# A change to a kernel

A Trainium2 kernel in Tile. Each change is traced through the code before it is run; then its result is given, and at the end why.

## The inputs

From the reference program:

~~~python
kernel_name = 'mk_conv_attn_hybrid_d2_conv_nhwc128_0ae400'
~~~

The reference program's inputs, by name, type and shape:

~~~text
x: float32 [4, 64, 64, 128]
L0_conv_in_proj_w: float32 [512, 128]
L0_conv_conv_w: float32 [256, 4]
L0_conv_conv_b: float32 [256]
L0_conv_x_proj_w: float32 [40, 256]
L0_conv_dt_proj_w: float32 [256, 8]
L0_conv_dt_proj_b: float32 [256]
L0_conv_A_log: float32 [256, 16]
L0_conv_D: float32 [256]
L0_conv_conv_w_b: float32 [256, 4]
L0_conv_conv_b_b: float32 [256]
L0_conv_x_proj_w_b: float32 [40, 256]
L0_conv_dt_proj_w_b: float32 [256, 8]
L0_conv_dt_proj_b_b: float32 [256]
L0_conv_A_log_b: float32 [256, 16]
L0_conv_D_b: float32 [256]
L0_conv_conv_w_s: float32 [256, 4]
L0_conv_conv_b_s: float32 [256]
L0_conv_x_proj_w_s: float32 [40, 256]
L0_conv_dt_proj_w_s: float32 [256, 8]
L0_conv_dt_proj_b_s: float32 [256]
L0_conv_A_log_s: float32 [256, 16]
L0_conv_D_s: float32 [256]
L0_conv_out_proj_w: float32 [128, 256]
L1_attn_rx_theta: float32 [8]
L1_attn_ry_theta: float32 [8]
L1_attn_w_comb: float32 [128, 128]
L1_attn_b_comb: float32 [128]
L1_attn_w1: float32 [512, 8]
L1_attn_b1: float32 [512]
L1_attn_w2: float32 [128, 512]
L1_attn_b2: float32 [128]
L1_attn_g1: float32 [128]
L1_attn_beta1: float32 [128]
L1_attn_g2: float32 [128]
L1_attn_beta2: float32 [128]
L1_ffn_gate_w: float32 [64, 128]
L1_ffn_gate_b: float32 [64]
L1_ffn_weight1: float32 [64, 129, 512]
L1_ffn_weight2: float32 [64, 513, 128]
~~~

## The kernel

This version passes the check below. Parts that the changes do not touch are left out, as marked.

~~~python
from contextlib import ExitStack
from itertools import chain
import math
import numpy as np
import concourse.bacc as bacc
import concourse.bass as bass
import concourse.tile as tile
from concourse import bass_utils, mybir
from concourse.masks import make_identity
F32 = mybir.dt.float32
AF = mybir.ActivationFunctionType
ALU = mybir.AluOpType
PSUM = bass.MemoryType.PSUM
P = 128
C = 128
L = 4096
NT = L // P
DI = 256
NS = 16
R = 8
SLICES = 16
BANKS = 5
ORDERS = {0: (0, 1, 2), 1: (1, 2, 0)}
T = 1024
NC = L // T
# ... lines 26 to 28 left out
H, D, FFN = 16, 8, 512
VW = 9
VJ = 60
QB = 512
# ... lines 33 to 37 left out
E = 64
TOP = 8
GE = 4
# ... lines 41 to 67 left out
PE = "pe"
# ... lines 69 to 71 left out
    more = True
# ... lines 73 to 85 left out
def turned(nc, a, turns, bias=None):
    if bias:
        nc.scalar.activation(turns, a, AF.Identity, scale=1.0 / (2.0 * math.pi), bias=bias[0])
        nc.scalar.activation(turns, turns, AF.Identity, bias=bias[1])
    else:
        nc.vector.tensor_scalar(turns, a, 1.0 / (2.0 * math.pi), ROUND, ALU.mult, ALU.add)
        nc.vector.tensor_scalar_sub(turns, turns, ROUND)
    nc.vector.scalar_tensor_tensor(a, turns, -TWO_PI_HI, a, ALU.mult, ALU.add)
    nc.vector.scalar_tensor_tensor(a, turns, -TWO_PI_LO, a, ALU.mult, ALU.add)
    if bias:
        nc.scalar.activation(a, a, AF.Abs)
    else:
        nc.vector.scalar_tensor_tensor(a, a, -1.0, a, ALU.mult, ALU.max)
# ... lines 99 to 104 left out
        return self.pool.tile([P, 512], F32, tag="bank", name=name)
# ... lines 106 to 112 left out
def scan_weights(nc, const, load, load_ps, ident, in_proj_w, out_proj_w, dirs):
# ... lines 114 to 117 left out
    ps = load_ps.tile([P, 512], F32, tag="ps", name="ps_in")
# ... lines 119 to 123 left out
    ps = load_ps.tile([P, 512], F32, tag="ps", name="ps_out")
# ... lines 125 to 128 left out
    for i, d in enumerate(dirs):
# ... lines 130 to 135 left out
            ps = load_ps.tile([P, 512], F32, tag="ps", name=f"ps_x{i}_{m}")
# ... lines 137 to 146 left out
        ps = load_ps.tile([P, 512], F32, tag="ps", name=f"ps_dt{i}")
# ... lines 148 to 153 left out
        w["D"] = const["all"].tile([P, DI // 32], F32, name=f"D{i}")
# ... lines 155 to 160 left out
            ps = load_ps.tile([P, 512], F32, tag="ps", name=f"ps_cv{i}_{k}")
            for m in range(2):
                cut = load.tile([P, C], F32, tag="cut", name=f"cut{i}_{k}_{m}")
# ... lines 164 to 175 left out
    while 0 not in inputs.normed:
# ... lines 177 to 183 left out
class Inputs:
    def __init__(self, tc, ctx, x, w_z, ws, cols, dram, ident):
        nc = self.nc = tc.nc
        self.x, self.w_z, self.ws, self.cols, self.dram, self.ident = x, w_z, ws, cols, dram, ident
        const = ctx.enter_context(tc.tile_pool(name="i_const", bufs=1))
        self.big = ctx.enter_context(tc.tile_pool(name="i_big", bufs=1))
        self.piece = ctx.enter_context(tc.tile_pool(name="i_piece", bufs=1))
        self.small = ctx.enter_context(tc.tile_pool(name="i_small", bufs=2))
        self.ps = ctx.enter_context(tc.tile_pool(name="i_ps", bufs=BANKS, space=PSUM))
        group = const.tile([P, 32, 4], F32, name="group")
        nc.gpsimd.memset(group, 0.25)
        nc.gpsimd.affine_select(
            out=group, in_=group, compare_op=ALU.is_ge, fill=0.0,
            base=0, pattern=[[-4, 32], [0, 4]], channel_multiplier=1,
        )
        nc.gpsimd.affine_select(
            out=group, in_=group, compare_op=ALU.is_ge, fill=0.0,
            base=3, pattern=[[4, 32], [0, 4]], channel_multiplier=-1,
# ... lines 202 to 204 left out
        self.held = 0
# ... lines 206 to 214 left out
    def pieces(self, images):
        for b in images:
            self.sz[b] = self.dram.tile([DI, L], F32, name=f"d_sz_{b}")
            yield self.norm(b)
            for turn, order in enumerate(orders(b)):
                if order == 2:
                    yield self.slices(b)
                for c in range(NC):
                    yield self.of_chunk(b, order, c)
                    third, at = divmod(turn * NC + c, 3)
# ... lines 225 to 241 left out
        for _ in range(6 if b else 1):
# ... lines 243 to 265 left out
        ps = yield from self.bank(f"gm_{b}")
# ... lines 267 to 273 left out
        ps = yield from self.bank(f"gv_{b}")
# ... lines 275 to 284 left out
    def slices(self, b):
# ... lines 286 to 288 left out
        to = xs[:, 3:].rearrange("p (j i) -> p j i", i=SLICES)
# ... lines 290 to 295 left out
    def gate(self, b, g):
# ... lines 297 to 299 left out
        for m in range(2):
            for i in range(2):
                at = 3 + g * T + i * 512
# ... lines 303 to 315 left out
    def of_chunk(self, b, order, c):
        while b not in self.normed or (order == 2 and b not in self.sliced):
            yield WAIT
        src = self.sliced[b] if order == 2 else self.normed[b]
        nc, w, key = self.nc, self.ws[order], f"{b}_{order}_{c}"
# ... lines 321 to 328 left out
        def reads(k, g):
            at = c * T + g * 512
# ... lines 331 to 351 left out
        for g, cut in enumerate(halves):
# ... lines 353 to 362 left out
        for m in range(2):
            for g, cut in enumerate(halves):
                at = 32 * (2 * m + g)
# ... lines 366 to 390 left out
class Scans:
    AHEAD = 2
    def __init__(self, tc, ctx, ws, ident, bank, dram):
        nc = self.nc = tc.nc
        self.ws, self.bank, self.dram = ws, bank, dram
        const = ctx.enter_context(tc.tile_pool(name="s_const", side="right", bufs=1))
        self.rows = ctx.enter_context(tc.tile_pool(name="s_rows", side="right", bufs=2))
        self.deep = ctx.enter_context(tc.tile_pool(name="s_deep", side="right", bufs=3))
        self.small = ctx.enter_context(tc.tile_pool(name="s_small", side="right", bufs=2))
# ... lines 400 to 407 left out
        self.sums, self.steps, self.stored, self.did = {}, {}, {}, set()
    def of_image(self, b, made, alone=False):
        nc = self.nc
        self.steps[b] = self.stored[b] = 0
        for order in range(1, 3):
# ... lines 413 to 416 left out
        spread, ends, tiles, stores = {}, {}, {}, []
# ... lines 418 to 431 left out
        def load(s):
# ... lines 433 to 437 left out
            at = 8 * (4 * k + j)
# ... lines 439 to 457 left out
        def inputs(s):
# ... lines 459 to 462 left out
            elif j % 2 == 0:
                tiles["du", s] = self.deep.tile([P, T], F32, tag="dB", bufs=3, name=f"dB_{b}_{s}")
            nc.vector.tensor_mul(tiles["du", s], du, spread[order, c, "B", j % 2])
        def step(s):
            order, c, k, j = steps[s]
            at = 4 * k + j
            dA, dB = tiles.pop(("delta", s)), tiles["du", s]
            tag = "dA" if alone and j % 2 else "h"
            h = self.deep.tile([P, T], F32, tag=tag, bufs=2, name=f"h_{b}_{s}")
            first = 0.0 if c == 0 else ends[order, c - 1][:, at : at + 1]
            nc.vector.tensor_tensor_scan(h, dA, dB, first, ALU.mult, ALU.add)
            if c < NC - 1:
                nc.gpsimd.tensor_copy(ends[order, c][:, at : at + 1], h[:, T - 1 :])
# ... lines 476 to 484 left out
            product(s)
        def product(s):
            order, c, k, j = steps[s]
            part, turn = divmod(4 * k + j - 8, 3)
            later = orders(b)[orders(b).index(order) + 1 :]
            chunk = (b, order, c + 1) if c + 1 < NC else (b, later[0], 0) if later else (b + 1, orders(b + 1)[0], 0)
            if part < 0 or turn == 1 or chunk not in made or early(*chunk):
                return
            of, m, at = made[chunk], part // 4, part % 4 * (T // 4)
            cut = slice(m * P, (m + 1) * P), slice(at, at + T // 4)
            if turn == 0:
                for name in ("delta", "u"):
                    t = self.extra.tile([P, T // 4], F32, tag=f"x_{name}", name=f"x_{name}_{b}_{s}")
                    nc.sync.dma_start(out=t, in_=of[name][cut])
                    tiles["x", name] = t
            else:
                t, u = tiles.pop(("x", "delta")), tiles.pop(("x", "u"))
                nc.vector.tensor_mul(t, t, u)
                nc.gpsimd.dma_start(out=of["du"][cut], in_=t)
        def total(s, y):
            order, c, k, j = steps[s]
            hC = tiles.pop(("du", s))
# ... lines 507 to 511 left out
        def out(s, y):
            order, c, k, j = steps[s]
            u = tiles.pop(("u", s - 3))
# ... lines 515 to 520 left out
            nc.vector.scalar_tensor_tensor(into, u, self.ws[order]["D"][:, k : k + 1], y, ALU.mult, ALU.add)
            self.stored[b] += 1
            if alone:
                stores.append(lambda: store(order, c, k, o, nc.sync))
            else:
                store(order, c, k, o, nc.gpsimd)
        def store(order, c, k, o, by):
            if order == 0:
                to = self.sums[b, order, c][32 * k : 32 * k + 32]
                by.dma_start(out=to.rearrange("p (g t) -> g p t", g=4), in_=o)
                return
            to = self.sums[b, order][32 * k : 32 * k + 32]
            for g in range(4):
                rows = o[32 * g : 32 * g + 32]
                if order == 1:
                    end = L - c * T - g * (T // 4)
                    by.dma_start(out=to[:, end - T // 4 : end], in_=rows)
                else:
                    n = T // 4 // SLICES
                    at = (4 * c + g) * n
                    by.dma_start(
                        out=to.rearrange("p (i j) -> p i j", i=SLICES)[:, :, at : at + n],
# ... lines 543 to 545 left out
        def have(s):
            while (b,) + steps[s][:2] not in made:
# ... lines 548 to 551 left out
        if b == 0:
            for w in self.ws:
                nc.scalar.activation(w["A"], w["A"], AF.Exp)
# ... lines 555 to 568 left out
        for s in range(n):
            if s + ahead < n:
                yield from have(s + ahead)
            turn = s % 4 if s >= 4 else None
            if turn == 1:
                while not self.bank.free:
                    self.did.add("wait")
# ... lines 576 to 579 left out
            if s + further < n:
                exp(s + further)
                self.did.add("exp")
            if turn in (1, 2):
                sums(s)
                self.did.add("sum")
            yield
            step(s)
            if turn == 2 and not alone:
                finish(s - 3, y)
            if turn == 0 and alone and s >= 8:
                finish(s - 5, y)
            if turn == 2 and stores:
                stores.pop()()
# ... lines 594 to 597 left out
        while not self.bank.free:
            self.did.add("wait")
# ... lines 600 to 608 left out
class Attention:
    def __init__(self, tc, ctx, w, gate, cols, ident, bank, dram, t1, w_out, scans, sz, x):
        nc = self.nc = tc.nc
        gate_w, gate_b = gate
        self.tc, self.cols, self.ident, self.bank, self.dram, self.t1 = tc, cols, ident, bank, dram, t1
        self.w_out, self.scans, self.sums, self.sz, self.x = w_out, scans, scans.sums, sz, x
        const = ctx.enter_context(tc.tile_pool(name="a_const", bufs=1))
        self.half_pi = column(nc, const, math.pi / 2.0, "a_half_pi")
# ... lines 617 to 620 left out
        self.theta = rows("rx_theta", D)
# ... lines 622 to 624 left out
        self.cos_ry = const.tile([D, 3], F32, name="cos_ry")
# ... lines 626 to 628 left out
        self.w1 = const.tile([D, FFN], F32, name="w1")
# ... lines 630 to 634 left out
        with tc.tile_pool(name="a_load", bufs=1) as load, tc.tile_pool(
            name="a_load_ps", bufs=2, space=PSUM
        ) as load_ps:
            raw = load.tile([P, C], F32, name="raw_comb")
            nc.sync.dma_start(out=raw, in_=w["w_comb"])
            ps = load_ps.tile([P, 512], F32, tag="ps", name="ps_comb")
            nc.tensor.transpose(ps[:, :C], raw, ident)
            nc.vector.tensor_copy(self.w_comb, ps[:, :C])
            raw = load.tile([P, 4, D], F32, name="raw_w1")
            nc.sync.dma_start(out=raw, in_=w["w1"].rearrange("(f p) d -> p f d", p=P))
            ps = load_ps.tile([P, 512], F32, tag="ps", name="ps_w1")
            for f in range(4):
                nc.tensor.transpose(ps[:D, f * P : (f + 1) * P], raw[:, f, :], ident)
            nc.vector.tensor_copy(self.w1, ps[:D])
            raw = load.tile([P, FFN], F32, name="raw_w2")
            nc.sync.dma_start(out=raw, in_=w["w2"])
            ps = load_ps.tile([P, 512], F32, tag="ps", name="ps_w2")
            for f in range(4):
                nc.tensor.transpose(ps[:, f * P : (f + 1) * P], raw[:, f * P : (f + 1) * P], ident)
            nc.vector.tensor_copy(self.w2.rearrange("p f c -> p (f c)"), ps)
            raw = load.tile([E, C], F32, name="raw_gate")
            nc.scalar.dma_start(out=raw, in_=gate_w)
            ps = load_ps.tile([P, 512], F32, tag="ps", name="ps_gate")
            nc.tensor.transpose(ps[:, :E], raw, ident[:E, :E])
            nc.vector.tensor_copy(self.gate, ps[:, :E])
        self.small = ctx.enter_context(tc.tile_pool(name="a_small", bufs=2))
        self.u, self.q, self.v, self.context, self.total, self.t2 = {}, {}, {}, {}, {}, {}
        self.xn, self.logits, self.angled, self.whole, self.closed = {}, {}, {}, {}, {}
        self.lag, self.cut = 0, False
        self.round = column(nc, const, ROUND, "round"), column(nc, const, -ROUND, "minus_round")
    def begin(self, loop):
        tc = self.tc
# ... lines 667 to 673 stand in the diff
        nc, self.ahead = self.nc, ahead
        self.one = ctx.enter_context(self.tc.tile_pool(name=f"a_one{n}", bufs=1))
        self.n, self.hidden = n, 0
        self.values = []
        for i in range(2 if opening else 0):
            v_g = self.one.tile([P, 4, 4, VJ], F32, tag=f"v_g{i}", name=f"v_g{n}_{i}")
            nc.gpsimd.memset(v_g, 0.0)
            heads = v_g[:, :, :, : 4 * VW].rearrange("p j t (k e) -> p j t k e", e=VW)
            for j in range(4):
                nc.gpsimd.memset(heads[:, j, :, :, D], 1.0)
            self.values.append((v_g, [heads[:, j, :, :, :D] for j in range(4)]))
    def piece(self, shape, tag, name):
        return self.one.tile(shape, F32, tag=tag, bufs=self.n, name=name)
    def tokens(self, b, g, angles):
        nc = self.nc
        xin = self.x[b].rearrange("(t p) c -> p t c", p=P)
        to = self.t1[b].rearrange("(t p) c -> p t c", p=P)
        cut, tiles = slice(g * 512, (g + 1) * 512), slice(g * 4, g * 4 + 4)
        c, part = divmod(g, T // 512)
        while self.scans.stored[b] < min(8 * (2 * NC + c + 1) + 2, 8 * 3 * NC):
            yield WAIT
        srcs = [(self.sums[b, 1], cut), (self.sums[b, 2], cut), (self.sums[b, 0, c], slice(part * 512, part * 512 + 512))]
# ... lines 696 to 698 left out
        for m in range(2):
            rows = slice(m * P, (m + 1) * P)
            parts = []
            for i, (src, cols) in enumerate(srcs + [(self.sz[b], cut)]):
# ... lines 703 to 705 left out
                parts.append(t)
# ... lines 707 to 709 left out
            for t, op in zip(parts[1:], (ALU.add, ALU.add, ALU.mult)):
                nc.vector.tensor_tensor(y, y, t, op)
            ys.append(y)
        yield
        for half in range(2):
            ps = yield from self.bank.take(f"out_{b}_{g}_{half}")
            for k in range(2):
                at = slice((2 * half + k) * P, (2 * half + k + 1) * P)
                for m in range(2):
                    nc.tensor.matmul(
                        ps[:, k * P : (k + 1) * P], ys[m][:, at], self.w_out[:, m, :], start=(m == 0), stop=(m == 1)
# ... lines 721 to 725 left out
        nc.gpsimd.dma_start(out=to[:, tiles, :], in_=x_g)
# ... lines 727 to 730 left out
        nc.vector.tensor_tensor(
            a.rearrange("p (h d) -> p h d", d=D), u.rearrange("p t (h d) -> p (t h) d", d=D),
            self.theta.unsqueeze(1).to_broadcast([P, 4 * H, D]), ALU.add,
        )
        yield
        turns = self.piece([P, 4 * H, D], "x1", name=f"turn_{b}_{g}")
        turned(nc, a, turns.rearrange("p h d -> p (h d)"), self.round if self.n == 4 else None)
# ... lines 738 to 743 left out
        for _ in range(n * self.lag):
# ... lines 745 to 760 left out
    def opening(self, b):
        self.u[b] = self.dram.tile([P, NT, C], F32, name=f"d_un_{b}")
        self.v[b] = self.dram.tile([P, 4, NT, VJ], F32, name=f"d_v_{b}")
        self.q[b] = self.dram.tile([H, 6, D, L], F32, name=f"d_q_{b}")
        self.angled[b] = 0
        angles, parts = [], []
        for half in range(2):
            angles.append(self.one.tile([P, 4, 512], F32, tag="h", bufs=self.n - 1, name=f"ang_{b}_{half}"))
            parts.append([self.tokens(b, 4 * half + g, angles[half]) for g in range(4)] + [self.heads(b, half, angles[half])])
            if self.n == 2:
                yield from flow(parts.pop(), 2, 3)
        yield from flow((piece for part in parts for piece in part), self.n, 3)
    def heads(self, b, half, angles):
        while self.angled[b] < 4 * half + 4:
            yield WAIT
        for _ in range(4 if self.n == 2 else 1):
            yield
        self.nc.scalar.activation(angles, angles, AF.Sin, bias=self.half_pi, scale=-1.0)
# ... lines 779 to 781 left out
    def rings(self, b, g, a):
        nc = self.nc
        cut = slice(g * 4, g * 4 + 4)
        a = a.rearrange("p (h d) -> p h d", d=D)
        v_g, values = self.values[g % 2]
        ring = self.piece([P, 4 * H, D], "x1", name=f"ring_{b}_{g}")
        copy = nc.scalar.copy if self.n == 4 else nc.vector.tensor_copy
        copy(ring[:, :, 1], a[:, :, 1])
        for d in range(2, D):
            nc.vector.tensor_mul(ring[:, :, d], ring[:, :, d - 1], a[:, :, d])
        copy(ring[:, :, 0], ring[:, :, D - 1])
        nc.vector.tensor_mul(ring[:, :, 1:], ring[:, :, 1:], a[:, :, 0:1].to_broadcast([P, 4 * H, D - 1]))
        by_j = ring.rearrange("p (t k j) d -> j p t k d", t=4, j=4)
        for j in range(4):
            copy(values[j], by_j[j])
        nc.gpsimd.dma_start(out=self.v[b][:, :, cut, :], in_=v_g)
        high, low = (t.rearrange("p h d -> p (h d)") for t in (a, ring))
        yield
        yield
        ps = yield from self.bank.take(f"qT_{b}_{g}")
        for t in range(4):
            nc.tensor.transpose(ps[:, t * P : (t + 1) * P], low[:, t * P : (t + 1) * P], self.ident)
        yield
        bits = mybir.dt.uint32
        nc.vector.tensor_single_scalar(high.bitcast(bits), ps.bitcast(bits), HIGH, ALU.bitwise_and)
        nc.vector.tensor_sub(low, ps, high)
        self.bank.leave()
        yield
        for x, t in enumerate((high, low, high, low, low, high)):
# ... lines 811 to 817 stand in the diff
        self.total[b] = self.dram.tile([L // QB, H, QB], F32, name=f"d_sum_{b}")
        self.whole[b] = 0
# ... lines 820 to 829 stand in the diff
        def fetch(at):
            if at >= len(chunks):
                return
            j, g = chunks[at]
            if held.get(g) != j:
                held[g] = j
                keys[g] = self.big.tile([P, QB], F32, tag="keys", bufs=10, name=f"key_{b}_{at}")
                halves(keys[g], j, slice(g * QB, (g + 1) * QB), 0)
                weights[g] = self.big.tile([P, 4, VJ], F32, tag="values", bufs=10, name=f"val_{b}_{at}")
                nc.sync.dma_start(out=weights[g], in_=self.v[b][:, j, g * 4 : g * 4 + 4, :])
            keys[f"{at}"], weights[f"{at}"] = keys[g], weights[g]
        def masked(j, qb):
# ... lines 842 to 876 stand in the diff
                for k in range(4):
                    h = 4 * k + j
                    nc.gpsimd.dma_start(
                        out=self.context[b][h * D : h * D + D, cut], in_=av[32 * k : 32 * k + D, :]
                    )
                nc.gpsimd.dma_start(
                    out=self.total[b][qb].rearrange("(k j) t -> j k t", j=4)[j], in_=av[D::32, :]
                )
# ... lines 885 to 906 stand in the diff
        self.whole[b] = L // QB
    def after(self, b, gs=range(L // QB), to=None):
        nc, blocks = self.nc, slice(gs[0], gs[-1] + 1)
        tiles = self.t1[b].rearrange("(t p) c -> p t c", p=P)
        mid = self.dram.tile([P, NT, C], F32, name=f"d_x1_{b}_{gs[0]}")
        share = self.dram.tile([len(gs), H, QB], F32, name=f"d_share_{b}_{gs[0]}")
        if b not in self.t2:
            self.t2[b] = self.dram.tile([P, NT, C], F32, name=f"d_t2_{b}")
            self.xn[b] = self.dram.tile([P, NT, C], F32, name=f"d_xn_{b}")
            self.logits[b] = self.dram.tile([E, L], F32, name=f"d_lg_{b}")
            self.closed[b] = 0
        while self.whole[b] < blocks.stop:
            yield WAIT
        z = self.small.tile([P, NT, D], F32, tag="z", bufs=1, name=f"z_{b}_{gs[0]}")
        def spread(name):
            return self.bc[name].unsqueeze(1).to_broadcast([P, 4, C])
        def flat(t):
            return t.rearrange("p t c -> p (t c)")
        def shares():
# ... lines 926 to 928 left out
            t = self.piece([P, len(gs) * H * QB // P], "p0", name=f"sum_{b}_{gs[0]}")
            nc.sync.dma_start(out=t, in_=rows(self.total[b][blocks]))
# ... lines 931 to 936 left out
        def first(g):
            cut = slice(g * 4, g * 4 + 4)
# ... lines 939 to 943 left out
            nc.sync.dma_start(
                out=part, in_=share[g - gs[0]].unsqueeze(1).to_broadcast([H, D, 512])
# ... lines 946 to 952 left out
            for half in range(2):
                ps = yield from self.bank.take(f"co_{b}_{g}_{half}")
                for k in range(2):
                    at = slice((2 * half + k) * P, (2 * half + k + 1) * P)
                    nc.tensor.matmul(ps[:, k * C : (k + 1) * C], cT[:, at], self.w_comb, start=True, stop=True)
# ... lines 958 to 965 left out
            nc.vector.tensor_copy(z[:, cut, :], u[:, :, :D])
            nc.gpsimd.dma_start(out=mid[:, cut, :], in_=u)
            yield
        def second(g):
            cut = slice(g * 4, g * 4 + 4)
            u = self.piece([P, 4, C], "x1", name=f"x1r_{b}_{g}")
            nc.sync.dma_start(out=u, in_=mid[:, cut, :])
# ... lines 973 to 975 left out
            for k in range(4):
                if k == 2:
                    yield from self.pause()
                nc.tensor.transpose(ps[:D, k * P : (k + 1) * P], z[:, g * 4 + k, :], self.ident)
            yield
            zT = self.piece([D, 512], "p0", name=f"zT_{b}_{g}")
            nc.vector.tensor_scalar_mul(zT, ps[:D], self.cos_ry[:, 2:3])
# ... lines 983 to 986 left out
            while self.hidden == max(1, self.n - 1):
# ... lines 988 to 990 left out
            for f in range(4):
                ps = yield from self.bank.take(f"h_{b}_{g}_{f}")
                for part in range(2):
                    cols = slice(part * QB // 2, (part + 1) * QB // 2)
# ... lines 995 to 998 left out
                if self.n == 2:
                    nc.vector.tensor_scalar(h[:, f, :], ps, self.b1[:, f : f + 1], 0.0, ALU.add, ALU.max)
# ... lines 1001 to 1029 left out
            for k in range(4):
                if k == 2:
                    yield from self.pause()
                nc.tensor.transpose(ps[:, k * P : (k + 1) * P], u[:, k, :], self.ident)
# ... lines 1034 to 1041 left out
            rows = slice(E, 2 * E) if to else slice(0, E)
            for part in range(2):
                cols = slice(part * QB // 2, (part + 1) * QB // 2)
# ... lines 1045 to 1048 left out
            if to:
                for t in to:
# ... lines 1051 to 1058 left out
        def cosines():
            turns = self.small.tile([P, NT, D], F32, tag="zturns", bufs=1, name=f"zturn_{b}_{gs[0]}")
            zs, turns = (t[:, 4 * gs[0] : 4 * blocks.stop, :] for t in (z, turns))
            turned(nc, zs, turns)
            for _ in range(4 if self.n == 2 else 0):
                yield
            nc.scalar.activation(zs, zs, AF.Sin, bias=self.half_pi, scale=-1.0)
# ... lines 1066 to 1068 left out
        yield from flow((first(g) for g in gs), self.n, 8 // self.n)
        yield from cosines()
        yield from flow((second(g) for g in gs), self.n, 32 // self.n)
DEEP = 12
class Experts:
    def __init__(self, tc, ctx, ident, weight1, weight2, block, nb):
        nc = self.nc = tc.nc
        self.tc, self.ident, self.weight1, self.weight2, self.block, self.nb = tc, ident, weight1, weight2, block, nb
        self.const = const = ctx.enter_context(tc.tile_pool(name="e_const", bufs=1, side="right"))
        self.some = ctx.enter_context(tc.tile_pool(name="e_some", bufs=2, side="right"))
# ... lines 1079 to 1082 left out
        self.chosen = [const.tile([P, L], F32, name=f"chosen_{j}") for j in range(nb // 2)]
        self.pooled = const.tile([P, E, 32], F32, name="pooled")
        nc.gpsimd.memset(self.pooled, 0.0)
        self.share = const.tile([P, nb // 2], F32, name="share")
        self.diagonal = const.tile([P, nb // 2, E], F32, name="diagonal")
        self.found, self.ahead, self.rooms = {}, [], 0
    def biases(self):
        nc, bank = self.nc, self.block.bank
# ... lines 1091 to 1093 left out
        cut = self.some.tile([E, 4, P], F32, tag="x", bufs=4, name="bias_cut")
        nc.vector.tensor_copy(cut, raw.rearrange("e (p k) -> e k p", k=4))
        yield
        ps = yield from bank.take("ps_bias")
        for k in range(4):
            nc.tensor.transpose(ps[:, k * E : (k + 1) * E], cut[:, k, :], self.ident[:E, :E])
# ... lines 1100 to 1103 left out
    def search(self, images, blocks):
        nc = self.nc
        rows = slice(images[0] % 2 * E, images[-1] % 2 * E + E)
        prob = self.const.tile([P, L], F32, tag="prob", name=f"prob_{images[0]}")
        best = self.some.tile([P, TOP + QB], F32, tag="best", bufs=1, name=f"best_{images[0]}")
        self.found[images] = rows, prob, best
        while self.block.closed[images[-1]] < blocks:
            yield WAIT
        for b in images:
            own = slice(b % 2 * E, b % 2 * E + E)
            nc.sync.dma_start(out=prob[own, : blocks * QB], in_=self.block.logits[b][:, : blocks * QB])
# ... lines 1115 to 1118 left out
        rows, prob, best = self.found[images]
        return prob[rows, blocks * QB :], best[rows, TOP : TOP + L - blocks * QB]
    def choice(self, images, blocks):
        nc, some, key = self.nc, self.some, images[0]
        rows, prob, best = self.found[images]
        top = some.tile([P, TOP], F32, tag="top", name=f"top_{key}")[rows]
# ... lines 1125 to 1131 left out
        nc.scalar.activation(top, top, AF.Exp, bias=low)
# ... lines 1133 to 1143 left out
        for b in images:
            own = slice(b % 2 * E, b % 2 * E + E)
# ... lines 1146 to 1150 left out
    def pool(self, b, g):
        nc, bank, rows = self.nc, self.block.bank, slice(b % 2 * E, b % 2 * E + E)
# ... lines 1153 to 1155 left out
        ps = yield from bank.take(f"wt_{b}_{g}")
        for i in range(4):
            at = (g * 4 + i) * P
# ... lines 1159 to 1167 left out
        ps = yield from bank.take(f"pool_{b}_{g}")
# ... lines 1169 to 1179 left out
        yield from flow((self.pool(b, g) for b in images for g in range(NT // 4)), 2, 3)
    def weights(self, stream, g, by):
        nc, es = self.nc, slice(g * GE, (g + 1) * GE)
# ... lines 1183 to 1190 left out
    def answer(self, g, w, o_all, pool):
        nc, bank = self.nc, self.block.bank
        w1, w2 = w
        ps = yield from bank.take(f"h_{g}")
# ... lines 1195 to 1203 left out
        ps = yield from bank.take(f"hT_{g}")
        for k in range(4):
            nc.tensor.transpose(ps[:, k * P : (k + 1) * P], raw[:, k, :], self.ident)
        yield
        h = pool.tile([P, 4, GE, 32], F32, tag="h", name=f"hs_{g}")
        nc.vector.tensor_tensor(
            h, ps.rearrange("p (k c b) -> p k c b", k=4, c=GE),
            self.bias_1[:, :, g * GE : (g + 1) * GE].unsqueeze(3).to_broadcast([P, 4, GE, 32]), ALU.add,
# ... lines 1212 to 1215 left out
        ps = yield from bank.take(f"o_{g}")
# ... lines 1217 to 1225 left out
    def room(self, ctx, n, side="left"):
        self.rooms += 1
        return ctx.enter_context(self.tc.tile_pool(name=f"e_stream{self.rooms}", bufs=n, side=side)), n
    def prefetch(self, room, by):
        pool, n = room
        for _ in range(n):
            self.ahead.append((self.weights(pool, len(self.ahead), by), pool))
    def answers(self, ctx, out):
        nc, tc, bank, nb = self.nc, self.tc, self.block.bank, self.nb
        once = ctx.enter_context(tc.tile_pool(name="e_once", bufs=1))
        pool = ctx.enter_context(tc.tile_pool(name="e_pool", bufs=2))
        deep = ctx.enter_context(tc.tile_pool(name="e_deep", bufs=DEEP))
        ng = E // GE
        n = len(self.ahead)
        loaded = {g: w for g, (w, _) in enumerate(self.ahead)}
        tokens = [(b, g) for j in range(nb // 2) for g in range(NT // 4) for b in (2 * j, 2 * j + 1)]
        ts = {}
        def bring(i):
            b, g = tokens[i]
            t = deep.tile([P, 4, C], F32, tag="t", name=f"t_{b}_{g}")
            nc.gpsimd.dma_start(out=t, in_=self.block.t2[b][:, g * 4 : g * 4 + 4, :])
            ts[b, g] = t
        o_all = once.tile([P, ng, C], F32, name="o_all")
        def group(g):
            yield from self.answer(g, loaded.pop(g), o_all, pool)
            if g + n < ng:
                loaded[g + n] = self.weights(self.ahead[g % n][1], g + n, nc.sync)
            elif len(ts) < DEEP:
                bring(len(ts))
        yield from flow((group(g) for g in range(ng)), 2, 4)
        for i in range(len(ts), DEEP):
            bring(i)
        answers = [once.tile([P, C], F32, name=f"answer_{j}") for j in range(nb // 2)]
        by_image = self.block.dram.tile([nb, E, C], F32, name="d_answers")
        for c in range(GE):
            (nc.sync, nc.scalar)[c % 2].dma_start(
                out=by_image.rearrange("b (g c) o -> c b g o", c=GE)[c], in_=o_all[32 * c : 32 * c + nb]
            )
        for j in range(nb // 2):
# ... lines 1265 to 1268 left out
        def scatter(i):
            pair = tokens[i : i + 2]
            banks = []
            for b, g in pair:
                banks.append((yield from bank.take(f"sc_{b}_{g}")))
            for k in range(4):
                for (b, g), ps in zip(pair, banks):
                    rows = slice(b % 2 * E, (b % 2 + 1) * E)
                    at = (g * 4 + k) * P
                    nc.tensor.matmul(
                        ps[:, k * C : (k + 1) * C], self.chosen[b // 2][rows, at : at + P], answers[b // 2][rows],
# ... lines 1280 to 1282 left out
            for (b, g), ps in zip(pair, banks):
                t = ts.pop((b, g))
# ... lines 1285 to 1291 left out
        yield from flow((scatter(i) for i in range(0, len(tokens), 2)), 2, 1)
class Pace:
# ... lines 1294 to 1299 left out
    def run(self, share):
        self.credit += share
        while self.credit >= 1 and not self.done:
            self.step()
    def turn(self, share, free):
        self.credit = min(self.credit + share, 3.0)
        while self.credit >= 1 and not self.done and (free or self.then is not PE):
            free = free and self.then is not PE
            self.step()
    def rest(self):
        while not self.done:
            self.run(1.0)
def tile_kernel(tc, ctx, x, in_proj_w, dirs, out_proj_w, attn, gate, weight1, weight2, out):
    nc = tc.nc
    nb = x.shape[0]
    ctx.enter_context(nc.allow_non_contiguous_dma(reason="small weight columns"))
    dram = ctx.enter_context(tc.tile_pool(name="dram", bufs=1, space=bass.MemoryType.DRAM))
    t1 = [dram.tile([L, C], F32, name=f"t1_{b}") for b in range(nb)]
    const = ctx.enter_context(tc.tile_pool(name="const", bufs=1))
    ident = const.tile([P, P], F32, name="ident")
    make_identity(nc, ident)
    cols = column(nc, const, 1e-5, "eps"), column(nc, const, -0.5, "mhalf")
    all_const = ctx.enter_context(tc.tile_pool(name="w_all", bufs=1))
    ws = []
    scanning = ExitStack()
    scans = Scans(tc, scanning, ws, ident, None, dram)
    with ExitStack() as fill:
        consts = {"all": all_const, "fill": fill.enter_context(tc.tile_pool(name="w_fill", bufs=1))}
        with tc.tile_pool(name="w_load", bufs=2) as load, tc.tile_pool(
            name="w_load_ps", bufs=2, space=PSUM
        ) as load_ps:
            w_z, w_out, made = scan_weights(nc, consts, load, load_ps, ident, in_proj_w, out_proj_w, dirs)
        ws.extend(made)
        inputs = Inputs(tc, fill, x, w_z, ws, cols, dram, ident)
        scans.bank = Bank(fill.enter_context(tc.tile_pool(name="s_bank", bufs=1, space=PSUM)), 1)
        scans.lone = fill.enter_context(tc.tile_pool(name="s_lone", bufs=1))
        scans.ps = fill.enter_context(tc.tile_pool(name="s_ps", bufs=1, space=PSUM))
        with tc.manual_schedule():
            first = Pace(decays(nc, dirs, ws, inputs), scans.of_image(0, inputs.made, True))
            others = Pace(flow(inputs.pieces(range(nb)), 2, 10))
            while not first.done:
# ... lines 1341 to 1343 left out
    bank = scans.bank = Bank(ctx.enter_context(tc.tile_pool(name="bank", bufs=1, space=PSUM)), 1)
    block = Attention(tc, ctx, attn, gate, cols, ident, bank, dram, t1, w_out, scans, inputs.sz, x)
    following = Pace(*(scans.of_image(b, inputs.made) for b in range(1, nb)))
    with ExitStack() as wide:
        block.pieces_of(wide, 4, 6)
        block.bank = Bank(wide.enter_context(tc.tile_pool(name="o_bank", bufs=6, space=PSUM)), 6)
        with tc.manual_schedule():
            opens = Pace(block.opening(0))
            while not opens.done:
                opens.run(1.0)
                following.run(0.15)
    block.bank = bank
    loop = ExitStack()
    block.begin(loop)
    scans.extra = loop.enter_context(tc.tile_pool(name="s_extra", bufs=1))
    with tc.manual_schedule():
        last = Pace()
        n = 3 * NC * NB
        for b in range(nb - 1):
            opens = Pace(block.opening(b + 1))
            def beside(i):
                left = 2.1 * (n + 1 - scans.steps.get(b + 1, 0))
                block.lag = 2 if left > 0.0 else 0
                scans.did.clear()
                following.run(min(1.3, max(0.5, left / max(1, 890 - i))))
                other = opens if last.done else last
# ... lines 1370 to 1377 left out
            block.loop(b, beside)
            while not last.done or not opens.done:
                ready = scans.steps.get(b + 1, 0) > n
                if not last.done or ready:
                    (opens if last.done else last).run(1.0)
                following.run(0.5 if ready else 1.0)
            last = Pace(block.after(b))
        following.rest()
    block.lag = 0
    scanning.close()
    experts = Experts(tc, ctx, ident, weight1, weight2, block, nb)
    experts.prefetch(experts.room(ctx, 1, "right"), nc.gpsimd)
    blocks = L // QB
    pairs = [(b, b + 1) for b in range(0, nb - 2, 2)] + [(nb - 2,), (nb - 1,)]
    with tc.manual_schedule():
        last = Pace(
            last.parts, experts.biases(),
            *(
                part for images in pairs[:-1]
                for part in (experts.search(images, blocks), experts.choice(images, blocks), experts.gather(images))
            ),
# ... lines 1399 to 1405 stand in the diff
    with ExitStack() as end:
        block.bank = Bank(end.enter_context(tc.tile_pool(name="end_ps", bufs=7, space=PSUM)), 7)
        with tc.manual_schedule():
            room = experts.room(end, 3)
            with ExitStack() as pieces:
                block.pieces_of(pieces, 1, opening=False)
                closing = block.after(nb - 1, range(blocks - 1, blocks), experts.rest(pairs[-1], blocks - 1))
                for i, _ in enumerate(closing):
                    if i == 2:
                        experts.prefetch(room, nc.scalar)
            experts.prefetch(experts.room(end, 1), nc.scalar)
            for _ in experts.choice(pairs[-1], blocks - 1):
                pass
            for _ in experts.gather(pairs[-1]):
                pass
            for _ in experts.answers(end, out):
                pass
MAMBA = ("conv_w", "conv_b", "x_proj_w", "dt_proj_w", "dt_proj_b", "A_log", "D")
# ... lines 1424 to 1432 left out
def kernel(**inputs):
    nc = bacc.Bacc("TRN2", target_bir_lowering=False, num_devices=1)
    arrays, w = {}, {}
    for name, a in inputs.items():
        a = np.ascontiguousarray(a)
        arrays[f"in_{name}_dram"] = a
        w[name] = nc.dram_tensor(
            f"in_{name}_dram", a.shape, mybir.dt.from_np(a.dtype), kind="ExternalInput"
        ).ap()
    shape = inputs["x"].shape
    out = nc.dram_tensor("out_0_dram", shape, F32, kind="ExternalOutput").ap()
# ... lines 1444 to 1447 left out
~~~

## The check

Each version is built for the chip and then run in the instruction-level simulator with its race detector on. The run must end, and the outputs must be finite and agree with the reference within bounds. A version can fail by a data race, a semaphore race, a deadlock, NaN or inf, wrong values, a read of memory that it has not written, or a refusal by the build. The simulator fills memory that was never written with NaN and refuses most reads of bytes that still belong to an earlier tile. Tile gives a tile its slot at its first write; tiles of one tag take their slots in the order in which the code first writes them, while other ready work may be reordered; a deadlock over slots is found when the kernel is built. The race detector takes semaphore waits and drains, with what follows from them, as order. Queue order serves between TensorE's matmuls and transposes, except in the row-tile case below; on another engine it does not order a compute instruction's write after an earlier compute instruction's read, whatever the distance. It also counts as data races, when nothing orders them, two engines on one PSUM bank and 32-partition quadrant, reads included; two matmuls from different row tiles of one tiling mode into one bank and quadrant; and two Pool instructions in which different Q7 cores both read or both write the same 16 partitions, the cores being counted from each operand's start partition. A wait on an engine's compute instruction covers its earlier compute instructions. Most reads of SBUF or PSUM bytes last written under another tensor's name are refused, padding included.

## Change 1, to the kernel above

~~~diff
--- before.py
+++ after.py
@@ -667,7 +667,7 @@
         self.pieces_of(loop, 2)
         self.big = loop.enter_context(tc.tile_pool(name="a_big", bufs=1))
         self.mid = loop.enter_context(tc.tile_pool(name="a_mid", bufs=2))
-        self.exps = loop.enter_context(tc.tile_pool(name="a_exps", bufs=4))
+        self.exps = loop.enter_context(tc.tile_pool(name="a_exps", bufs=5))
         self.ps_s = loop.enter_context(tc.tile_pool(name="a_ps_s", bufs=3, space=PSUM))
         self.ps_o = loop.enter_context(tc.tile_pool(name="a_ps_o", bufs=1, space=PSUM))
     def pieces_of(self, ctx, n, ahead=2, opening=True):
@@ -811,7 +811,7 @@
             nc.sync.dma_start(out=self.q[b][:, x, :, g * 512 : (g + 1) * 512], in_=t)
             if x % 3 == 2:
                 yield
-    def loop(self, b, beside, by_block=False):
+    def loop(self, b, beside, by_block=False, mirror=False):
         nc = self.nc
         self.cut = by_block
         self.context[b] = self.dram.tile([P, L], F32, name=f"d_ctx_{b}")
@@ -820,10 +820,18 @@
         turns = [(j, qb) for j in range(4) for qb in range(L // QB)]
         if by_block:
             turns.sort(key=lambda turn: turn[1])
-        rounds = [(j, qb, kc) for j, qb in turns for kc in range(NT)]
         queries, keys, weights, es, accs, later = {}, {}, {}, {}, {}, {}
-        chunks = [(j, g) for j, _ in turns for g in range(NT // 4)]
-        held = {}
+        rounds, chunks, held, mirrors = [], [], {}, []
+        for j, qb in turns:
+            order = [qb] + [g for g in range(NT // 4) if g != qb] if mirror else range(NT // 4)
+            base = len(chunks)
+            chunks += [(j, g) for g in order]
+            turn = [(j, qb, base + x // 4, x % 4) for x in range(NT)]
+            if mirror:
+                own, turn = [(j, qb, base, kind) for kind in ("top", "odd", "even")], turn[4:]
+                turn = own[:1] + turn[:9] + own[1:2] + turn[9:18] + own[2:] + turn[18:]
+            rounds += turn
+        per = len(rounds) // len(turns)
         def halves(to, j, cut, first):
             src = self.q[b].rearrange("(k j) x d t -> j k (x d) t", j=4)[j]
             nc.sync.dma_start(out=to, in_=src[:, first * D : (first + 4) * D, cut])
@@ -842,35 +850,77 @@
             t = self.mid.tile([P, QB], F32, tag="qm", name=f"qm_{b}_{j}_{qb}")
             halves(t, j, slice(qb * QB, (qb + 1) * QB), 2)
             queries[j, qb] = t
+        def product(to, at, kind, k, cut):
+            rows = slice(32 * k, 32 * k + 32)
+            key = keys[f"{at}"][rows, kind * P : kind * P + P]
+            nc.tensor.matmul(
+                to, key.bitcast(F32R), queries[rounds[self.at][:2]][rows, cut].bitcast(F32R), start=True, stop=True,
+            )
         def scores(i):
-            j, qb, kc = rounds[i]
-            es[i] = []
-            cut = slice(kc % 4 * P, kc % 4 * P + P)
+            j, qb, at, kind = rounds[i]
+            self.at, es[i] = i, []
             for pair in range(2):
                 s_ps = self.ps_s.tile([P, 2, QB], F32, tag="s", name=f"s_{b}_{i}_{pair}")
                 for k in range(2):
-                    at = 32 * (2 * pair + k)
-                    rows = slice(at, at + 32)
-                    nc.tensor.matmul(
-                        s_ps[:, k, :], keys[f"{i // 4}"][rows, cut].bitcast(F32R), queries[j, qb][rows, :].bitcast(F32R),
-                        start=True, stop=True,
-                    )
+                    if kind == "odd":
+                        product(s_ps[:, k, :384], at, 1, 2 * pair + k, slice(128, 512))
+                        product(s_ps[:, k, 384:], at, 3, 2 * pair + k, slice(384, 512))
+                    elif kind == "even":
+                        product(s_ps[:, k, :256], at, 2, 2 * pair + k, slice(256, 512))
+                    else:
+                        product(s_ps[:, k, :], at, 0 if kind == "top" else kind, 2 * pair + k, slice(0, 512))
                 e = self.exps.tile([P, 2, QB], F32, tag="e", name=f"e_{b}_{i}_{pair}")
-                nc.scalar.activation(e, s_ps, AF.Exp, scale=1.0 / math.sqrt(D))
+                wide = slice(0, 256 if kind == "even" else 512)
+                nc.scalar.activation(e[:, :, wide], s_ps[:, :, wide], AF.Exp, scale=1.0 / math.sqrt(D))
                 es[i].append(e)
+        def add(j, qb, at, kc, k, cut, e, start=False, stop=False):
+            v = weights[f"{at}"][:, kc, :]
+            nc.tensor.matmul(
+                accs[j, qb][32 * k : 32 * k + 32, cut], v[:, k * VW : k * VW + 32], e, start=start, stop=stop,
+            )
         def values(i):
-            j, qb, kc = rounds[i]
-            if kc == 0:
+            j, qb, at, kind = rounds[i]
+            if i % per == 0:
                 accs[j, qb] = self.ps_o.tile([P, QB], F32, tag="acc", name=f"acc_{b}_{j}_{qb}")
-            v = weights[f"{i // 4}"][:, kc % 4, :]
             for k in range(4):
-                nc.tensor.matmul(
-                    accs[j, qb][32 * k : 32 * k + 32, :], v[:, k * VW : k * VW + 32],
-                    es[i][k // 2][:, k % 2, :], start=(kc == 0), stop=(kc == NT - 1),
-                )
-            del es[i]
+                if kind == "even":
+                    add(j, qb, at, 2, k, slice(256, 512), es[i][k // 2][:, k % 2, :256])
+                elif kind == "odd":
+                    add(j, qb, at, 1, k, slice(128, 512), es[i][k // 2][:, k % 2, :384])
+                else:
+                    kc = 0 if kind == "top" else kind
+                    add(j, qb, at, kc, k, slice(0, 512), es[i][k // 2][:, k % 2, :], i % per == 0, i % per == per - 1)
+            if kind == "odd":
+                for k in range(4):
+                    add(j, qb, at, 3, k, slice(384, 512), es[i][k // 2][:, k % 2, 384:])
+            if kind == "top":
+                turned(i, [(0, 1), (0, 2)])
+                mirrors.append((i, [(0, 3)]))
+            elif kind == "odd":
+                turned(i, [(1, 2), (1, 3)])
+            elif kind == "even":
+                turned(i, [(2, 3)])
+            if i not in (m[0] for m in mirrors):
+                del es[i]
+        def block_of(i, r, c, k):
+            return es[i][k // 2][:, k % 2, (c - r) * P : (c - r) * P + P]
+        def turned(i, blocks):
+            j, qb, at, _ = rounds[i]
+            n = len(blocks)
+            ps = self.ps_s.tile([P, 2, QB], F32, tag="s", name=f"t_{b}_{i}_{blocks[0][1]}")
+            for x, (r, c) in enumerate(blocks):
+                for k in range(4):
+                    nc.tensor.transpose(ps[:, x, k * P : k * P + P], block_of(i, r, c, k), self.ident)
+            m = self.mid.tile([P, 2, 4, P], F32, tag="mirror", bufs=1, name=f"m_{b}_{i}_{blocks[0][1]}")
+            nc.vector.tensor_copy(m[:, :n].rearrange("p x k t -> p x (k t)"), ps[:, :n])
+            def added():
+                for x, (r, c) in enumerate(blocks):
+                    for k in range(4):
+                        add(j, qb, at, c, k, slice(r * P, r * P + P), m[:, x, k, :])
+            waiting.append(added)
+        waiting = []
         def sums(j, qb, i):
-            av = self.mid.tile([P, QB], F32, tag="av", name=f"av_{b}_{j}_{qb}")
+            av = self.mid.tile([P, QB], F32, tag="av", bufs=1, name=f"av_{b}_{j}_{qb}")
             (nc.vector.tensor_copy if by_block else nc.scalar.copy)(av, accs.pop((j, qb)))
             cut = slice(qb * QB, (qb + 1) * QB)
             def store():
@@ -885,22 +935,30 @@
                 if by_block and j == 3:
                     self.whole[b] = qb + 1
             later[i + 3] = store
-        masked(0, 0)
+        masked(*turns[0])
         for at in range(3):
             fetch(at)
         scores(0)
-        for i, (j, qb, kc) in enumerate(rounds):
-            if i % 4 == 0:
-                fetch(i // 4 + 3)
+        seen = -1
+        for i, (j, qb, at, kind) in enumerate(rounds):
+            if at > seen:
+                seen = at
+                fetch(at + 3)
             if i + 1 < len(rounds):
                 scores(i + 1)
-            if kc == NT - 12 and i + 12 < len(rounds):
+            if i % per == per - 12 and i + 12 < len(rounds):
                 masked(*rounds[i + 12][:2])
             if i in later:
                 later.pop(i)()
+            while waiting:
+                waiting.pop()()
+            for of, blocks in mirrors:
+                turned(of, blocks)
+                del es[of]
+            mirrors.clear()
             beside(i)
             values(i)
-            if kc == NT - 1:
+            if i % per == per - 1:
                 sums(j, qb, i)
         for i in sorted(later):
             later[i]()
@@ -1399,7 +1457,7 @@
             block.after(nb - 1, range(0, 4)), block.after(nb - 1, range(4, 6)), block.after(nb - 1, range(6, blocks - 1)),
             experts.search(pairs[-1], blocks - 1),
         )
-        block.loop(nb - 1, lambda i: last.turn(1.5, i % 3 > 0 or i > 830), True)
+        block.loop(nb - 1, lambda i: last.turn(1.55, i % 3 > 0 or i > 804), True, True)
         last.rest()
         block.cut = False
     loop.close()
~~~

### Trace

**Step 1. Hunks.**
- `a_exps` bufs 4→5: tag `e`, 4096 B per slot.
- `loop` gains `mirror`.
- `rounds` become `(j, qb, chunk, kind)`; under mirror the own chunk is first, and its four rounds become `top`, `odd`, `even`.
- `product`/`scores`: narrower matmuls into tag `s`; Exp on `wide`.
- `add`/`values`: partial-column accumulation into `acc`; `turned` adds transposes into tag `s`, a DVE copy into new tag `mirror` (bufs=1), deferred adds.
- `av` gets bufs=1.
- Main loop: fetch by `seen`, flush of `waiting` and `mirrors`, `per` replaces `NT`.
- Last image runs with mirror; pacing constants change.

**Step 2. Non-mirror calls.** `order = range(8)`, `at = base + x//4 = i//4`, `kind = x%4`, `per = 32`. `at > seen` fires at i%4==0. `start`/`stop` equal the old `kc == 0` and `kc == 31`. This path emits what it did before.

**Step 3. Mirror rounds.** `turn[4:]` holds 28 rounds; with three own rounds `per = 31`, 992 in all. Positions: 0 top, 1–9 normal, 10 odd, 11–19 normal, 20 even, 21–30 normal. The constants agree: 830·31/32 = 804, 1.5·32/31 ≈ 1.55. `masked` fires at position 19, and i+12 is position 0 of the next turn. At position 30 `kind` is 3, a full-width round with stop.

**Step 4. Keys residency.** Does the own chunk survive until position 20? Turns are sorted by qb, so j changes every turn and every chunk is fetched anew, into `bufs=10`. `at` is base at 0, base+1 at 1, base+2 at 5, base+3 at 9, base+4 at 14, base+5 at 18, base+6 at 23, base+7 at 27. At position 20 the newest fetch is base+8; live tiles base..base+8 are 9. At 23, base+9 makes 10. At 27, base+10 needs a slot left by an earlier tile; base is the one held longest. Its last reader is the `added` of `even`, flushed at position 21. No slot wait points forward.

**Step 5. Symmetry.** Is the own block symmetric? The stored order is `(high, low, high, low, low, high)`. Keys take x=0..3: high, low, high, low. Queries take x=2..5: high, low, low, high. The product is hh+ll+hl+lh, the full q·q, symmetric up to rounding. With the key chunk g = qb, score block (key r, query c) transposed gives (key c, query r). The shadowing name `turned` is local to `loop`; `tokens` and `cosines` still see the module function.

**Step 6. Coverage of 16 blocks (key, query).**
- top: key 0 × queries 0–3; mirrors (1,0), (2,0), (3,0).
- odd: key 1 × queries 1–3 in columns 0:384, key 3 × query 3 in 384:512; mirrors (2,1), (3,1).
- even: key 2 × queries 2–3; mirror (3,2).

The direct blocks number 4+3+1+2 = 10, the mirrors 6, total 16, none twice. `block_of` offset `(c-r)*P`: top (0,3) → 384; odd (1,2) → 128, (1,3) → 256, since column 0 is query 128; even (2,3) → 128, within the 256 written. `added` uses weights `kc = c` and columns `r*P`, matching (key c, query r).

**Step 7. Unwritten reads.** For `even`, matmul writes `s_ps[:, k, :256]`, Exp reads `wide = 0:256`, later reads of `e` stay in `:256`. For `odd`, 0:512 is fully written. In `turned` the four transposes fill `ps[:, x, 0:512]`, and the copy reads only `ps[:, :n]`; `added` reads `m[:, x]` for x < n. Every read has a writer under its own name.

**Step 8. Written-bits.** The Trainium skill, "PSUM — Partial Sum Buffer", states that a first matmul clears bits, not data, over its bank and quadrants. In `odd`, the second `start=True` product clears bits over the first's 384 columns, but nothing accumulates there and Exp reads data. Transposes into one bank likewise never accumulate. In `acc`, position 0 is `top`, full 512 columns with start, per quadrant k; all partial adds follow with `start=False` on set bits. The last `added` is at position 21, ahead of stop at 30.

**Step 9. Row tiles.** Do two row tiles write one bank? `s_ps` is two banks, bank k written from rows `32*(2*pair+k)`. Both `odd` products into bank k use the same rows, so queue order serves. Transposes and adds use all 128 rows. A reused `s` slot is released by its ACT or DVE reader, and the next writer waits on that release, which follows the earlier matmuls. The DVE copy reads its own tile's banks only.

**Step 10. `e` slots (5).** At i = top: es[i] holds 2, `scores(i+1)` 2 more: 4. At i+1, es[top] is kept, so `scores(i+2)` wants tiles 5 and 6. Tile 5 takes the free slot. Tile 6 needs a release of e_top_0, whose last reader is the deferred `turned(top, [(0,3)])`, traced after `scores(i+2)`. This is a wait on a later-traced instruction; does it close a cycle?

**Step 11. Following that wait.** Exp into e_{i+2}_1 on ACT waits for the (0,3) transposes on PE. Those need an `s` slot. `s` tiles in write order: s_{i+1}_0, s_{i+1}_1, t_top_1, s_{i+2}_0, s_{i+2}_1, t_top_3. With three slots: s_{i+2}_0 and s_{i+2}_1 follow the releases of s_{i+1}_0 and s_{i+1}_1 or earlier; t_top_3 needs t_top_1 released, by the DVE copy into m, or s_{i+2}_0, by the Exp into tile 5. Neither depends on the blocked Exp. PE order at i+1: scores(i+2) matmuls, `added`, transposes (0,3), `beside` work, values(i+1). The instructions before the transposes need s slots, m_top_1, keys, queries, weights and the `acc` already taken, none from the blocked Exp. The transposes run, e_top_0 and e_top_1 release, and Exp proceeds. The fifth slot is not even needed by the t_top_1 path, yet gives a second release. DVE: the copy t_top_1→m was traced at i; any `beside` DVE work ahead of it was traced earlier than the blocked Exp. The pacing bodies are left out, but only earlier-traced work sits ahead in those queues.

**Step 12. `mirror` slot (1).** m_top_1 is read by `added`, flushed by `while waiting` before `for of, blocks in mirrors` writes m_top_3. m_top_3's `added` flushes at position 2. odd's m is written at 10, read at 11; even's at 20, 21. At the next top the slot is free. `waiting` never holds two entries at a flush. `del es[i]` at odd follows `turned`, and `added` reads only m.

**Step 13. `av` bufs=1.** `sums` at position 30 writes av, stored at i+3; the next write comes 31 rounds later. The wait points backward.

**Step 14. Space.** SBUF per partition: `e` +4096 B, `av` −2048 B, `mirror` 2·4·128·4 = +4096 B; net +6144 B. `mirror` is first written after `scanning.close()`, but whether the pool reserves it throughout is not printed, and the total cannot be formed. PSUM is unchanged: 6 + 1 + 1 banks.

**Step 15. Operands.** Transposes read fp32 SBUF [128,128] slices of `e` into fp32 PSUM. The copy has one PSUM input and runs on DVE; `m[:, :n]` merges contiguous `k t`. F32R products of width 384, 128, 256 start at element-aligned PSUM columns; the Trainium skill states at most 512 columns per matmul and gives no further width rule for float32r.

**Step 16. Weighing.** Coverage, bits and reads close on printed lines. The riskiest new access is the sixth `e` tile waiting on the deferred (0,3) transposes; it is closed because `turned(of, blocks)` needs only an `s` slot freed by the earlier `tensor_copy(m[:, :n]..., ps[:, :n])`. Open risks, in order of meeting: a build refusal over 6144 B more SBUF, then a slot deadlock through unprinted pacing. Neither follows from the printed lines, so the version is expected to pass.

Verdict before the run: it passes the check (chance of passing: 66 in 100).

### Result

The version passed the check. It also gave the right result on a Trainium2 chip.

## Why change 1 passed

A near version failed with a data race:

~~~text
PsumBankConflict: PSUM bank conflict (core 0): PE WRITE(s_3_20_0_79313) and the earlier PE WRITE(s_3_20_0_79313) both use PSUM bank 1, partitions 0-31, and nothing orders them: the earlier instruction is PE instruction #33327 and engine PE is only synchronized with PE instructions through #33314. PSUM collision: two Tensor Engine matmuls from different row tiles (stationary operands at SBUF partitions 0 and 32, tiling mode 32x128) write the same PSUM bank quadrant (partitions 0-127 and 0-127) without ordering. The PE array runs different row tiles of one tiling mode concurrently; on trn2 this is NRT error 1004 (PSUM_COLLISION) at 4 or more fp32 columns per matmul and silently wrong sums at 1 [cut]
~~~

From that version to this one (the hunks that bear on the fault; 2 others are left out):

~~~diff
--- before.py
+++ after.py
@@ -860,18 +860,17 @@
             j, qb, at, kind = rounds[i]
             self.at, es[i] = i, []
-            for pair in range(1 if kind == "even" else 2):
+            for pair in range(2):
                 s_ps = self.ps_s.tile([P, 2, QB], F32, tag="s", name=f"s_{b}_{i}_{pair}")
-                if kind == "even":
-                    for k in range(4):
-                        product(s_ps[:, k // 2, k % 2 * 256 : k % 2 * 256 + 256], at, 2, k, slice(256, 512))
-                else:
-                    for k in range(2):
-                        if kind == "odd":
-                            product(s_ps[:, k, :384], at, 1, 2 * pair + k, slice(128, 512))
-                            product(s_ps[:, k, 384:], at, 3, 2 * pair + k, slice(384, 512))
-                        else:
-                            product(s_ps[:, k, :], at, 0 if kind == "top" else kind, 2 * pair + k, slice(0, 512))
+                for k in range(2):
+                    if kind == "odd":
+                        product(s_ps[:, k, :384], at, 1, 2 * pair + k, slice(128, 512))
+                        product(s_ps[:, k, 384:], at, 3, 2 * pair + k, slice(384, 512))
+                    elif kind == "even":
+                        product(s_ps[:, k, :256], at, 2, 2 * pair + k, slice(256, 512))
+                    else:
+                        product(s_ps[:, k, :], at, 0 if kind == "top" else kind, 2 * pair + k, slice(0, 512))
                 e = self.exps.tile([P, 2, QB], F32, tag="e", name=f"e_{b}_{i}_{pair}")
-                nc.scalar.activation(e, s_ps, AF.Exp, scale=1.0 / math.sqrt(D))
+                wide = slice(0, 256 if kind == "even" else 512)
+                nc.scalar.activation(e[:, :, wide], s_ps[:, :, wide], AF.Exp, scale=1.0 / math.sqrt(D))
                 es[i].append(e)
         def add(j, qb, at, kc, k, cut, e, start=False, stop=False):
~~~

The weakest place is `product`: its stationary operand is `keys[...][rows, ...]` with `rows = slice(32 * k, 32 * k + 32)`, so each head is its own row tile. The Trainium skill, "PSUM — Partial Sum Buffer", states that TensorE writes from different row tiles of one tiling mode into one bank and quadrant collide (error 1004 from 4 fp32 columns); the message agrees.

`s_ps` is `[P, 2, QB]` fp32, 2048 B per index, one bank per `k`. `product(s_ps[:, k, :256], at, 2, 2 * pair + k, slice(256, 512))` keeps one head per bank and leaves half the bank unused. Both `odd` products into bank `k` share their rows, so queue order serves. The original `s_ps[:, k, :]` was protected the same way.

The near version wrote `s_ps[:, k // 2, k % 2 * 256 : k % 2 * 256 + 256]` for four heads, so k = 0 and k = 1 shared a bank. The message names `s_3_20_0`, round 20, the first `even` round, with stationary operands at partitions 0 and 32: those two heads. At 256 columns each, error 1004 is expected on a chip (not run).

`wide = slice(0, 256 ...)` stops Exp from reading the unwritten half. This version was also right on a chip.

The trace in hindsight. Step 9 decided it: bank k is written only from rows `32*(2*pair+k)`. Step 16 ranked the `e` slot wait riskiest instead.

Step 4 is false at least three times. "live tiles base..base+8 are 9": base+1 to base+4 are last read by position 17, so at position 20 `values` has 5 live and `keys` 4. "At 23, base+9 makes 10" is false likewise: only base+6 to base+9 are live there. "Its last reader is the `added` of `even`" fits tag `values`; the `keys` tile is last read by `scores(20)`, traced at position 19. The conclusion stands. Step 12's "`added` reads only m" is inexact: `add` also reads `weights`; it does not read `es`, which is what that step needs.

Step 11 rested on left-out pacing lines; its "fifth slot is not even needed" is not run. Step 14 formed no total; Step 15 closed on an absent rule. The result settles the 6144 B, the slot deadlock and the float32r widths.

To carry over. When a change packs narrower matmul outputs into a PSUM tile, list for each bank the start partition of every stationary operand that writes it; 32-row operands from different partitions, in one tiling mode, need separate banks or quadrants, or a wait or an explicit drain between them. Where part of a bank is then left unwritten, check that its readers are narrowed to match.
